# A change to a kernel

A Trainium2 kernel in Tile for eight cores. Each change is traced through the code before it is run; then its result is given, and at the end why.

## The inputs

From the reference program:

~~~python
kernel_name = 'mk_flamingo_gated_d1_seqx_r4_c3582e'
~~~

The reference program's inputs, by name, type and shape, before any split over the cores:

~~~text
x: bfloat16 [16, 256, 512]
ctx_1024: bfloat16 [16, 256, 256]
fside_BxSx2_0: bfloat16 [16, 256, 2]
g_xattn: bfloat16 [1]
g_ffn: bfloat16 [1]
L0_xattn_Wq: bfloat16 [512, 512]
L0_xattn_Wkv: bfloat16 [256, 1024]
L0_xattn_Wout: bfloat16 [512, 512]
L0_xattn_bout: bfloat16 [512]
L0_ffn_gate_w: bfloat16 [512, 8]
L0_ffn_up_w: bfloat16 [512, 2048]
L0_ffn_down_w: bfloat16 [2048, 512]
L0_ffn_expert_weight: bfloat16 [512, 512]
L0_ffn_ln_gamma: bfloat16 [512]
L0_ffn_ln_beta: bfloat16 [512]
~~~

## The kernel

This version passes the check below.

~~~python
import numpy as np
import ml_dtypes
import concourse.bass as bass
from concourse import mybir
from contextlib import ExitStack
BF = mybir.dt.bfloat16
F32 = mybir.dt.float32
ACT = mybir.ActivationFunctionType
OP = mybir.AluOpType
ENG = mybir.EngineType
NB = 2
NTOK = 256
EPS = 1e-5
def input_shard_spec():
    m = ("core_a", "core_b", "hbm")
    return {
        "x": (m, None, None),
        "ctx_1024": (m, None, None),
        "fside_BxSx2_0": (m, None, None),
    }
def _consts():
    cols = {}
    parts = []
    n = 0
    def put(name, a):
        nonlocal n
        a = np.asarray(a, np.float32)
        full = np.zeros((128, a.shape[1]), np.float32)
        full[: a.shape[0]] = a
        cols[name] = (n, n + a.shape[1])
        parts.append(full)
        n += a.shape[1]
    d = np.arange(128)
    put("ident", np.eye(128))
    freq = 10000.0 ** (-np.arange(4) / 4.0)
    f = np.zeros((2, 128))
    for i in range(128):
        r = i % 16
        f[r // 8, i] = freq[(r % 8) // 2] / (2 * np.pi) * (-1.0 if r % 2 == 0 else 1.0)
    rows = []
    rest = f.copy()
    for _ in range(3):
        h = rest.astype(ml_dtypes.bfloat16).astype(np.float64)
        rows.append(h)
        rest = rest - h
    fs = np.concatenate(rows + [np.zeros((2, 128))], 0)
    fc = fs.copy()
    fc[6, :] = 0.25
    put("fsin", fs)
    put("fcos", fc)
    even = ((d // 16) % 2 == 0).astype(np.float32)
    put("mask", np.stack([even, 1 - even], 1))
    return np.concatenate(parts, 1).astype(ml_dtypes.bfloat16), cols
def kernel(tc, ins, outs):
    nc = tc.nc
    out = outs[0]
    cdata, cc_ = _consts()
    cdram = nc.inline_tensor(cdata, name="consts_d")
    NCOL = cdata.shape[1]
    groups = [list(range(8))]
    with ExitStack() as st:
        P1 = st.enter_context(tc.tile_pool(name="one", bufs=1))
        PW = st.enter_context(tc.tile_pool(name="work", bufs=2))
        PP = st.enter_context(tc.tile_pool(name="probs", bufs=4))
        PS_L = st.enter_context(tc.tile_pool(name="psl", bufs=2, space=bass.MemoryType.PSUM))
        PS_M = st.enter_context(tc.tile_pool(name="psm", bufs=3, space=bass.MemoryType.PSUM))
        PS_1 = st.enter_context(tc.tile_pool(name="ps1", bufs=1, space=bass.MemoryType.PSUM))
        cst = P1.tile([128, NCOL], BF, name="cst")
        x = [P1.tile([128, 2, 512], BF, name=f"x{b}") for b in range(NB)]
        cx = [P1.tile([128, 2, 256], BF, name=f"cx{b}") for b in range(NB)]
        pos = P1.tile([128, NB, 2, 2], BF, name="pos")
        wq = P1.tile([128, 4, 512], BF, name="wq")
        wk = P1.tile([128, 2, 512], BF, name="wk")
        wv = P1.tile([128, 2, 512], BF, name="wv")
        wo = P1.tile([128, 4, 512], BF, name="wo")
        we = P1.tile([128, 4, 512], BF, name="we")
        wg = P1.tile([128, 4, 8], BF, name="wg")
        wu = [P1.tile([128, 4, 1024], BF, name=f"wu{i}") for i in range(2)]
        wd = [P1.tile([128, 8, 512], BF, name=f"wd{i}") for i in range(2)]
        gx = P1.tile([128, 1], BF, name="gx")
        gf = P1.tile([128, 1], BF, name="gf")
        bo = P1.tile([128, 512], BF, name="bo")
        gam = P1.tile([128, 512], BF, name="gam")
        bet = P1.tile([128, 512], BF, name="bet")
        def bc(ap):
            return ap.unsqueeze(0).to_broadcast([128] + list(ap.shape))
        def rows(ap):
            return ap.rearrange("(k p) n -> p k n", p=128)
        ld = nc.sync.dma_start
        kvv = rows(ins["L0_xattn_Wkv"])
        ld(out=cx[0][:], in_=rows(ins["ctx_1024"][0]))
        ld(out=x[0][:], in_=rows(ins["x"][0]))
        nc.scalar.dma_start(out=pos[:], in_=ins["fside_BxSx2_0"].rearrange("b (t p) d -> p b t d", p=128))
        nc.scalar.dma_start(out=cst[:], in_=cdram[:, :])
        ld(out=wk[:], in_=kvv[:, :, 0:512])
        ld(out=wq[:], in_=rows(ins["L0_xattn_Wq"]))
        ld(out=wv[:], in_=kvv[:, :, 512:1024])
        ld(out=cx[1][:], in_=rows(ins["ctx_1024"][1]))
        ld(out=x[1][:], in_=rows(ins["x"][1]))
        ld(out=gx[:], in_=bc(ins["g_xattn"][:]))
        ld(out=bo[:], in_=bc(ins["L0_xattn_bout"][:]))
        ld(out=wo[:], in_=rows(ins["L0_xattn_Wout"]))
        ld(out=wg[:], in_=rows(ins["L0_ffn_gate_w"]))
        ld(out=we[:], in_=rows(ins["L0_ffn_expert_weight"]))
        upv = rows(ins["L0_ffn_up_w"])
        dnv = rows(ins["L0_ffn_down_w"])
        for i in range(2):
            ld(out=wu[i][:], in_=upv[:, :, i * 1024:(i + 1) * 1024])
        ld(out=gf[:], in_=bc(ins["g_ffn"][:]))
        ld(out=gam[:], in_=bc(ins["L0_ffn_ln_gamma"][:]))
        ld(out=bet[:], in_=bc(ins["L0_ffn_ln_beta"][:]))
        for i in range(2):
            ld(out=wd[i][:], in_=dnv[:, 8 * i:8 * i + 8])
        def C(name):
            a, b = cc_[name]
            return cst[:, a:b]
        ident = C("ident")
        maskf = P1.tile([128, 2], F32, name="maskf")
        mhalf = P1.tile([128, 8], F32, name="mhalf")
        nc.gpsimd.memset(mhalf[:], -0.5)
        pos8 = P1.tile([128, NB, 2, 8], BF, name="pos8")
        nc.gpsimd.memset(pos8[:], 1.0)
        Va = P1.tile([128, NB, 2, 32, 17], BF, name="Va")
        nc.gpsimd.memset(Va[:, :, :, :, 16:17], 1.0)
        wqs = P1.tile([128, 4, 512], BF, name="wqs")
        wks = P1.tile([128, 2, 512], BF, name="wks")
        sint = P1.tile([128, NB, NTOK], BF, name="sint")
        cost = P1.tile([128, NB, NTOK], BF, name="cost")
        posT = P1.tile([8, NB * NTOK], BF, name="posT")
        MAGIC = 12582912.0
        xnT = P1.tile([128, NB, 4, NTOK], BF, name="xnT")
        cT = P1.tile([128, NB, 2, NTOK], BF, name="cT")
        QT = P1.tile([128, NB, 4, NTOK], BF, name="QT")
        KM = P1.tile([128, NB, 4, 2, NTOK], BF, name="KM")
        aT = P1.tile([128, NB, 4, NTOK], BF, name="aT")
        x2 = P1.tile([128, NB, 2, 512], F32, name="x2")
        xnT2 = P1.tile([128, NB, 4, NTOK], BF, name="xnT2")
        ysend = P1.tile([128, NB, 2, 512], BF, name="ysend")
        hT = P1.tile([128, 16, NTOK], BF, name="hT")
        recv = [[P1.tile([128, 8, 512], BF, name=f"recv{b}{t}") for t in range(2)] for b in range(NB)]
        tgx = P1.tile([128, 1], F32, name="tgx")
        tgf = P1.tile([128, 1], F32, name="tgf")
        gamt = P1.tile([128, 512], BF, name="gamt")
        bett = P1.tile([128, 512], F32, name="bett")
        bot = P1.tile([128, 512], F32, name="bot")
        vcopy = nc.vector.tensor_copy
        def acopy(o, i):
            nc.scalar.activation(o, i, ACT.Copy)
        def mmtile(shape, dt, name):
            return PS_M.tile(shape, dt, name=name, tag="mm")
        def swap(dst, src):
            for c in range(2):
                nc.gpsimd.tensor_copy(dst.rearrange("p k (i c) -> p k i c", c=2)[:, :, :, c],
                                      src.rearrange("p k (i c) -> p k i c", c=2)[:, :, :, 1 - c])
        def tables():
            for i in range(3):
                vcopy(pos8[:, :, :, 2 * i:2 * i + 2], pos[:])
            pp = mmtile([8, NB, 2, 128], BF, "pp")
            for b in range(NB):
                for t in range(2):
                    nc.tensor.transpose(pp[:, b, t, :], pos8[:, b, t, :], ident)
            vcopy(posT[:], pp[:].rearrange("p b t c -> p (b t c)"))
            for fn, tab in (("fcos", cost), ("fsin", sint)):
                tp = mmtile([128, NB * NTOK], F32, "tp")
                nc.tensor.matmul(tp[:], C(fn)[0:8, :], posT[:], start=True, stop=True)
                rn = PW.tile([128, NB * NTOK], F32, name="rn", tag="fw")
                nc.vector.tensor_scalar(rn[:], tp[:], MAGIC, MAGIC, OP.add, OP.subtract)
                rr = PW.tile([128, NB * NTOK], F32, name="rr", tag="fy")
                nc.vector.tensor_tensor(rr[:], tp[:], rn[:], OP.subtract)
                nc.scalar.activation(tab[:].rearrange("p b n -> p (b n)"), rr[:], ACT.Sin, scale=6.2831845)
        def layernorm_stats(src, nt, tag):
            st_ = PW.tile([128, nt, 6], F32, name="st", tag=tag + "st")
            mv = PW.tile([128, nt, 2], F32, name="mv", tag=tag + "mv")
            for t in range(nt):
                nc.vector.bn_stats(st_[:, t, :], src(t))
                nc.vector.bn_aggr(mv[:, t, :], st_[:, t, :])
            ve = PW.tile([128, nt], F32, name="ve", tag=tag + "ve")
            rs = PW.tile([128, nt], F32, name="rs", tag=tag + "rs")
            nc.gpsimd.tensor_scalar(ve[:], mv[:, :, 1], EPS, None, OP.add)
            nc.gpsimd.tensor_tensor(rs[:], ve[:], mhalf[:, 0:nt], OP.pow)
            return mv, rs
        def transposes(dst, src, n, cp):
            tp_ = mmtile([128, n, 128], BF, "tp_")
            for k in range(n):
                nc.tensor.transpose(tp_[:, k, :], src[:, k * 128:(k + 1) * 128], ident)
            cp(dst, tp_[:])
        def ctx_front(b):
            tp_ = mmtile([128, 2, NTOK], BF, "tpc")
            for t in range(2):
                for k in range(2):
                    nc.tensor.transpose(tp_[:, k, t * 128:(t + 1) * 128], cx[b][:, t, k * 128:(k + 1) * 128], ident)
            acopy(cT[:, b], tp_[:])
        fr = {}
        def x_stats(b):
            mv, rs = layernorm_stats(lambda t: x[b][:, t, :], 2, "l1")
            fr[b] = []
            for t in range(2):
                xn = PW.tile([128, 512], BF, name="xn")
                nc.vector.tensor_scalar(xn[:], x[b][:, t, :], mv[:, t, 0:1], rs[:, t:t + 1], OP.subtract, OP.mult)
                fr[b].append(xn)
        def x_front(b, t):
            transposes(xnT[:, b, :, t * 128:(t + 1) * 128], fr[b][t], 4, vcopy)
        def rope(wa, wb, nk, rhs, b, t):
            pr = mmtile([128, 2, NTOK], F32, "pr")
            for w_, o in ((wa, 0), (wb, 1)):
                for k in range(nk):
                    nc.tensor.matmul(pr[:, o, :], w_[:, k, t * 128:(t + 1) * 128], rhs[:, b, k, :],
                                     start=(k == 0), stop=(k == nk - 1))
            t1 = PW.tile([128, NTOK], BF, name="t1")
            t2 = PW.tile([128, NTOK], BF, name="t2")
            nc.vector.tensor_tensor(t1[:], pr[:, 0, :], cost[:, b, :], OP.mult)
            nc.vector.tensor_tensor(t2[:], pr[:, 1, :], sint[:, b, :], OP.mult)
            return t1, t2
        def k_proj(b, t):
            t1, t2 = rope(wk, wks, 2, cT, b, t)
            kk = PW.tile([128, NTOK], BF, name="kk")
            nc.vector.tensor_tensor(kk[:], t1[:], t2[:], OP.add)
            for e in range(2):
                nc.vector.tensor_scalar(KM[:, b, t, e, :], kk[:], maskf[:, e:e + 1], None, OP.mult)
        def q_proj(b, t):
            t1, t2 = rope(wq, wqs, 4, xnT, b, t)
            nc.vector.tensor_tensor(QT[:, b, t, :], t1[:], t2[:], OP.add)
        def v_proj(b, kt):
            pv = mmtile([128, 512], F32, "pv")
            for k in range(2):
                nc.tensor.matmul(pv[:], cT[:, b, k, kt * 128:(kt + 1) * 128], wv[:, k, :], start=(k == 0), stop=(k == 1))
            acopy(Va[:, b, kt, :, 0:16], pv[:].rearrange("p (h c) -> p h c", c=16))
        U_ps = {}
        an_ = {}
        def scores(b, t, e):
            lg = [PS_L.tile([128, 2, 2, NTOK], F32, name="lg", tag="lg") for _ in range(2)]
            for kt in range(2):
                for j in range(4):
                    r = slice(32 * j, 32 * j + 32)
                    nc.tensor.matmul(lg[j // 2][:, j % 2, kt, :], KM[r, b, t, e, kt * 128:(kt + 1) * 128], QT[r, b, t, :],
                                     start=True, stop=True, tile_position=(32 * j, 0))
            prs = []
            for jp in range(2):
                pr = PP.tile([128, 2, 2, NTOK], BF, name="pr_", tag="P")
                nc.scalar.activation(pr[:], lg[jp][:], ACT.Exp, scale=0.25)
                prs.append(pr)
            return prs
        def weigh(b, t, e, prs):
            if e == 0:
                U_ps[b, t] = PS_1.tile([128, 2, 8, 17], F32, name="U", tag="U")
            U = U_ps[b, t]
            for j in range(4):
                hh = 2 * j + e
                for qt in range(2):
                    for kt in range(2):
                        nc.tensor.matmul(U[:, qt, hh, :], prs[j // 2][:, j % 2, kt, qt * 128:(qt + 1) * 128],
                                         Va[:, b, kt, 8 * t + hh, :], start=(kt == 0), stop=(kt == 1),
                                         skip_group_check=True)
            if e == 1:
                R = PW.tile([128, 2, 8], F32, name="R")
                nc.vector.reciprocal(R[:], U[:, :, :, 16])
                an = PW.tile([128, 2, 8, 16], BF, name="an")
                nc.vector.tensor_tensor(an[:], U[:, :, :, 0:16], R[:].unsqueeze(3).to_broadcast([128, 2, 8, 16]), OP.mult)
                an_[b, t] = an
        def attn_T(b, t):
            tp_ = mmtile([128, NTOK], BF, "tpa")
            for qt in range(2):
                nc.tensor.transpose(tp_[:, qt * 128:(qt + 1) * 128], an_[b, t][:, qt].rearrange("p h c -> p (h c)"), ident)
            vcopy(aT[:, b, t, :], tp_[:])
        def prep(b):
            for t in range(2):
                nc.gpsimd.tensor_tensor(x2[:, b, t, :], x[b][:, t, :], bot[:], OP.add)
        def out_proj(b, t):
            po = mmtile([128, 512], F32, "po")
            for k in range(4):
                nc.tensor.matmul(po[:], aT[:, b, k, t * 128:(t + 1) * 128], wo[:, k, :], start=(k == 0), stop=(k == 3))
            nc.vector.scalar_tensor_tensor(x2[:, b, t, :], po[:], tgx[:, 0:1], x2[:, b, t, :], OP.mult, OP.add)
            mv, rs = layernorm_stats(lambda _: x2[:, b, t, :], 1, "l2")
            xn = PW.tile([128, 512], BF, name="xn2")
            nc.vector.tensor_scalar(xn[:], x2[:, b, t, :], mv[:, 0, 0:1], rs[:, 0:1], OP.subtract, OP.mult)
            fr[b, t] = xn
        def mid(b, t):
            transposes(xnT2[:, b, :, t * 128:(t + 1) * 128], fr[b, t], 4, vcopy)
            nc.gpsimd.tensor_tensor(x2[:, b, t, :], x2[:, b, t, :], bett[:], OP.add)
        Es = {}
        def expert(b, t):
            tk = slice(t * 128, (t + 1) * 128)
            pg = mmtile([128, 8], F32, "pg")
            for k in range(4):
                nc.tensor.matmul(pg[:], xnT2[:, b, k, tk], wg[:, k, :], start=(k == 0), stop=(k == 3))
            m8 = PW.tile([128, 8], F32, name="m8")
            nc.vector.max(m8[:], pg[:])
            s2 = PW.tile([128, 1], F32, name="s2")
            nc.vector.tensor_tensor(s2[:], m8[:, 0:1], m8[:, 1:2], OP.add)
            pe = mmtile([128, 512], F32, "pe")
            for k in range(4):
                nc.tensor.matmul(pe[:], xnT2[:, b, k, tk], we[:, k, :], start=(k == 0), stop=(k == 3))
            es = PW.tile([128, 512], F32, name="es", tag="fw")
            nc.scalar.activation(es[:], pe[:], ACT.Copy, scale=s2[:, 0:1])
            Es[b, t] = es
        def up(b, m2):
            ph = mmtile([128, 2, NTOK], F32, "ph")
            for mm in range(2):
                m = 2 * m2 + mm
                for k in range(4):
                    nc.tensor.matmul(ph[:, mm, :], wu[m // 8][:, k, (m % 8) * 128:(m % 8 + 1) * 128], xnT2[:, b, k, :],
                                     start=(k == 0), stop=(k == 3))
            r = PW.tile([128, 2, NTOK], BF, name="r")
            if b == 0:
                nc.vector.tensor_scalar(r[:], ph[:], 0.0, None, OP.max)
                nc.gpsimd.tensor_tensor(hT[:, 2 * m2:2 * m2 + 2, :], r[:], r[:], OP.mult)
            else:
                nc.scalar.activation(r[:], ph[:], ACT.Relu)
                nc.vector.tensor_tensor(hT[:, 2 * m2:2 * m2 + 2, :], r[:], r[:], OP.mult)
        pd_ = {}
        def down(b, t, part):
            if part == 0:
                pd_[b, t] = mmtile([128, 512], F32, "pd")
            pd = pd_[b, t]
            for k in range(8 * part, 8 * part + 8):
                nc.tensor.matmul(pd[:], hT[:, k, t * 128:(t + 1) * 128], wd[k // 8][:, k % 8, :],
                                 start=(k == 0), stop=(k == 15))
            if part == 0:
                return
            y = PW.tile([128, 512], F32, name="y", tag="fy")
            nc.vector.tensor_tensor(y[:], pd[:], Es[b, t][:], OP.add)
            mv, rs = layernorm_stats(lambda _: y[:], 1, "l3")
            yn = PW.tile([128, 512], BF, name="yn")
            nc.vector.tensor_scalar(yn[:], y[:], mv[:, 0, 0:1], rs[:, 0:1], OP.subtract, OP.mult)
            y2 = PW.tile([128, 512], BF, name="y2")
            nc.vector.tensor_tensor(y2[:], yn[:], gamt[:], OP.mult)
            nc.vector.tensor_tensor(ysend[:, b, t, :], y2[:], x2[:, b, t, :], OP.add)
        def send(b, t):
            rv = recv[b][t]
            with tc.collective(replica_groups=groups, shared_outs=[rv[:]], sems=1) as cc:
                (rs_,) = cc.sems
                inc = cc.remote_dma_broadcast_einops(rv[:], ysend[:, b, t, :], remote_sem=rs_, repeat="R p f -> S p R f")
                cc.wait_inc(rs_, inc, acquire=[rv[:]])
            ov = out.rearrange("(r b) (t p) d -> b t p r d", b=NB, p=128)
            nc.sync.dma_start(out=ov[b, t], in_=rv[:])
        with tc.manual_schedule(engines={ENG.PE}):
            swap(wks[:], wk[:])
            swap(wqs[:], wq[:])
            vcopy(maskf[:], C("mask"))
            tables()
            ctx_front(0)
            x_stats(0)
            k_proj(0, 0)
            x_front(0, 0)
            x_front(0, 1)
            q_proj(0, 0)
            nc.scalar.activation(tgx[:], gx[:], ACT.Tanh)
            nc.scalar.activation(tgf[:], gf[:], ACT.Tanh)
            nc.gpsimd.tensor_scalar(bot[:], bo[:], tgx[:, 0:1], None, OP.mult)
            prep(0)
            nc.gpsimd.tensor_scalar(gamt[:], gam[:], tgf[:, 0:1], None, OP.mult)
            nc.gpsimd.tensor_scalar(bett[:], bet[:], tgf[:, 0:1], None, OP.mult)
            prep(1)
            def attention(b, fill):
                prev = None
                for s in range(8):
                    t, e = s // 2, s % 2
                    prs = scores(b, t, e)
                    if prev is not None:
                        weigh(b, *prev)
                    for f in fill[s]:
                        f()
                    if prev is not None and prev[1] == 1:
                        attn_T(b, prev[0])
                    prev = (t, e, prs)
                weigh(b, *prev)
            L = lambda f, *a: (lambda: f(*a))
            fill0 = [
                [L(v_proj, 0, 0), L(v_proj, 0, 1), L(k_proj, 0, 1)],
                [L(q_proj, 0, 1), L(ctx_front, 1)],
                [L(k_proj, 0, 2), L(x_stats, 1), L(q_proj, 0, 2)],
                [L(k_proj, 0, 3), L(q_proj, 0, 3)],
                [L(x_front, 1, 0), L(x_front, 1, 1), L(k_proj, 1, 0)],
                [L(q_proj, 1, 0), L(v_proj, 1, 0), L(v_proj, 1, 1)],
                [L(k_proj, 1, 1), L(q_proj, 1, 1)],
                [L(k_proj, 1, 2), L(q_proj, 1, 2)],
            ]
            attention(0, fill0)
            fill1 = [
                [L(attn_T, 0, 3), L(k_proj, 1, 3), L(q_proj, 1, 3)],
                [L(out_proj, 0, 0), L(out_proj, 0, 1)],
                [L(mid, 0, 0), L(mid, 0, 1), L(up, 0, 0)],
                [L(up, 0, 1), L(up, 0, 2)],
                [L(up, 0, 3), L(up, 0, 4)],
                [L(up, 0, 5), L(up, 0, 6)],
                [L(up, 0, 7), L(expert, 0, 0)],
                [L(expert, 0, 1), L(down, 0, 0, 0)],
            ]
            attention(1, fill1)
            attn_T(1, 3)
            down(0, 0, 1)
            send(0, 0)
            out_proj(1, 0)
            out_proj(1, 1)
            down(0, 1, 0)
            down(0, 1, 1)
            send(0, 1)
            mid(1, 0)
            mid(1, 1)
            for m2 in range(8):
                up(1, m2)
            expert(1, 0)
            expert(1, 1)
            down(1, 0, 0)
            down(1, 0, 1)
            send(1, 0)
            down(1, 1, 0)
            down(1, 1, 1)
            send(1, 1)
~~~

## The check

Each version is built for the chip and then run in the instruction-level simulator with its race detector on. The run must end, and the outputs must be finite and agree with the reference within bounds. A version can fail by a data race, a semaphore race, a deadlock, NaN or inf, wrong values, a read of memory that it has not written, or a refusal by the build. The simulator fills memory that was never written with NaN and refuses most reads of bytes that still belong to an earlier tile. Tile gives a tile its slot at its first write; tiles of one tag take their slots in the order in which the code first writes them, while other ready work may be reordered; a deadlock over slots is found when the kernel is built.

## Change 1, to the kernel above

~~~diff
--- before.py
+++ after.py
@@ -225,6 +225,65 @@
             for k in range(2):
                 nc.tensor.matmul(pv[:], cT[:, b, k, kt * 128:(kt + 1) * 128], wv[:, k, :], start=(k == 0), stop=(k == 1))
             acopy(Va[:, b, kt, :, 0:16], pv[:].rearrange("p (h c) -> p h c", c=16))
+        Rall = P1.tile([128, NB, 4, 2, 8], F32, name="Rall")
+        ones1 = P1.tile([128, 1], BF, name="ones1")
+        nc.gpsimd.memset(ones1[:], 1.0)
+        LO, HI = 2.0 ** -64, 2.0 ** 64
+        def guard_flag(b):
+            Rb = Rall[:, b].rearrange("p t q h -> p (t q h)")
+            c = PW.tile([128, 64], F32, name="gc")
+            nc.vector.tensor_scalar(c[:], Rb, LO, HI, OP.max, OP.min)
+            bad = PW.tile([128, 64], BF, name="gbad")
+            bs = PW.tile([128, 1], F32, name="gbs")
+            nc.vector.scalar_tensor_tensor(bad[:], c[:], 1.0, Rb, OP.mult, OP.not_equal, accum_out=bs[:])
+            bb = PW.tile([128, 1], BF, name="gbb")
+            vcopy(bb[:], bs[:])
+            pf = mmtile([1, 1], F32, "pf")
+            nc.tensor.matmul(pf[:], bb[:], ones1[:], start=True, stop=True)
+            fl = PW.tile([1, 1], mybir.dt.int32, name="gfl")
+            vcopy(fl[:], pf[:])
+            return fl
+        def guard(b, fl):
+            rv = nc.values_load(fl[0:1, 0:1], engines=(ENG.PE, ENG.Activation, ENG.DVE, ENG.Pool, ENG.SP), min_val=0, max_val=8192)
+            with tc.If(rv > 0):
+                with tc.For_i(0, 4, 1) as t:
+                    qf = PW.tile([128, NTOK], BF, name="qf", tag="qf")
+                    vcopy(qf[:], QT[:, b, bass.ds(t, 1), :].rearrange("p o n -> p (o n)"))
+                    kf = PW.tile([128, 2, NTOK], BF, name="kf", tag="kf")
+                    vcopy(kf[:], KM[:, b, bass.ds(t, 1), :, :].rearrange("p o e n -> p (o e) n"))
+                    vf = PW.tile([128, 2, 8, 17], BF, name="vf", tag="vf")
+                    vcopy(vf[:], Va[:, b, :, bass.ds(t * 8, 8), :])
+                    for qt in range(2):
+                        qs = slice(qt * 128, qt * 128 + 128)
+                        U = mmtile([128, 8, 17], F32, "Uf")
+                        for hh in range(8):
+                            j, e = hh // 2, hh % 2
+                            r = slice(32 * j, 32 * j + 32)
+                            ps = mmtile([128, NTOK], F32, "fs")
+                            nc.tensor.matmul(ps[:], qf[r, qs], kf[r, e, :],
+                                             start=True, stop=True, tile_position=(32 * j, 0))
+                            mx = PW.tile([128, 1], F32, name="fmx")
+                            nc.vector.tensor_reduce(mx[:], ps[:], mybir.AxisListType.X, OP.max)
+                            nm = PW.tile([128, 1], F32, name="fnm")
+                            nc.vector.tensor_scalar(nm[:], mx[:], -0.25, None, OP.mult)
+                            pr = PW.tile([128, NTOK], BF, name="fpr", tag="fpr")
+                            nc.scalar.activation(pr[:], ps[:], ACT.Exp, bias=nm[:], scale=0.25)
+                            pt = mmtile([128, 2, 128], BF, "fpt")
+                            for kt in range(2):
+                                nc.tensor.transpose(pt[:, kt, :], pr[:, kt * 128:kt * 128 + 128], ident)
+                            ptc = PW.tile([128, 2, 128], BF, name="fptc", tag="fptc")
+                            vcopy(ptc[:], pt[:])
+                            for kt in range(2):
+                                nc.tensor.matmul(U[:, hh, :], ptc[:, kt, :],
+                                                 vf[:, kt, hh, :],
+                                                 start=(kt == 0), stop=(kt == 1), skip_group_check=True)
+                        R = PW.tile([128, 8], F32, name="fR")
+                        nc.vector.reciprocal(R[:], U[:, :, 16])
+                        an = PW.tile([128, 8, 16], BF, name="fan")
+                        nc.vector.tensor_tensor(an[:], U[:, :, 0:16], R[:].unsqueeze(2).to_broadcast([128, 8, 16]), OP.mult)
+                        tp_ = mmtile([128, 128], BF, "ftp")
+                        nc.tensor.transpose(tp_[:], an[:].rearrange("p h c -> p (h c)"), ident)
+                        vcopy(aT[:, b, bass.ds(t, 1), qs].rearrange('p o n -> p (o n)'), tp_[:])
         U_ps = {}
         an_ = {}
         def scores(b, t, e):
@@ -252,10 +311,10 @@
                                          Va[:, b, kt, 8 * t + hh, :], start=(kt == 0), stop=(kt == 1),
                                          skip_group_check=True)
             if e == 1:
-                R = PW.tile([128, 2, 8], F32, name="R")
-                nc.vector.reciprocal(R[:], U[:, :, :, 16])
+                R = Rall[:, b, t]
+                nc.vector.reciprocal(R, U[:, :, :, 16])
                 an = PW.tile([128, 2, 8, 16], BF, name="an")
-                nc.vector.tensor_tensor(an[:], U[:, :, :, 0:16], R[:].unsqueeze(3).to_broadcast([128, 2, 8, 16]), OP.mult)
+                nc.vector.tensor_tensor(an[:], U[:, :, :, 0:16], R.unsqueeze(3).to_broadcast([128, 2, 8, 16]), OP.mult)
                 an_[b, t] = an
         def attn_T(b, t):
             tp_ = mmtile([128, NTOK], BF, "tpa")
@@ -376,18 +435,22 @@
                 [L(k_proj, 1, 2), L(q_proj, 1, 2)],
             ]
             attention(0, fill0)
+            FL = []
             fill1 = [
-                [L(attn_T, 0, 3), L(k_proj, 1, 3), L(q_proj, 1, 3)],
-                [L(out_proj, 0, 0), L(out_proj, 0, 1)],
+                [L(attn_T, 0, 3), L(k_proj, 1, 3), L(q_proj, 1, 3), lambda: FL.append(guard_flag(0))],
+                [lambda: guard(0, FL[0]), L(out_proj, 0, 0), L(out_proj, 0, 1)],
                 [L(mid, 0, 0), L(mid, 0, 1), L(up, 0, 0)],
                 [L(up, 0, 1), L(up, 0, 2)],
                 [L(up, 0, 3), L(up, 0, 4)],
                 [L(up, 0, 5), L(up, 0, 6)],
                 [L(up, 0, 7), L(expert, 0, 0)],
-                [L(expert, 0, 1), L(down, 0, 0, 0)],
+                [L(expert, 0, 1)],
             ]
             attention(1, fill1)
             attn_T(1, 3)
+            FL.append(guard_flag(1))
+            guard(1, FL[1])
+            down(0, 0, 0)
             down(0, 0, 1)
             send(0, 0)
             out_proj(1, 0)
~~~

### Trace

1. The hunks in order.
 - Hunk 1 adds `Rall` [128,2,4,2,8] F32 and `ones1` in pool `one`. It adds `guard_flag`, with `gc`, `gbad`, `gbs`, `gbb`, `gfl` in `work` and `pf` in PSUM tag "mm". It adds `guard`, a `values_load`, an `If` and a four-trip `For_i`, with "mm" tiles `Uf`, `fs`, `fpt`, `ftp` and new `work` tags.
 - Hunk 2 replaces `work` tile `R` in `weigh` by `Rall[:, b, t]`.
 - Hunk 3 adds the flag and guard calls to `fill1` and after `attn_T(1, 3)`. It moves `down(0, 0, 0)` from the last fill to after `guard(1, FL[1])`.

2. Writers of `Rall`. `weigh` runs `nc.vector.reciprocal(R, U[:, :, :, 16])` when `e == 1`. U sliced is [128,2,8] and `Rall[:, b, t]` is [128,2,8]. For b=0 the four t values fill 4·2·8 = 64 columns. Is t=3 written before `guard_flag(0)` reads all 64? `attention(0)` closes with `weigh(b, *prev)` at (3,1), and `guard_flag(0)` comes later, in fill 0 of attention(1). For b=1 the final weigh also precedes `FL.append(guard_flag(1))`. Tile sees the same tile and makes the edge. Every byte has a writer.

3. The arithmetic of the flag. `c` is R clamped to [2^-64, 2^64], then `c*1.0 not_equal Rb` gives 0 or 1 with an F32 `accum_out`. A normal R gives c equal to R exactly, because max and min return an operand. `bs` lies between 0 and 64, and BF holds those integers exactly. The matmul of `bb` [128,1] with `ones1` [128,1] gives [1,1] in PSUM; K=128, M=1, N=1. The sum is at most 8192, which matches `max_val=8192`. `gbad` in BF is never read; the accumulator is F32. `ones1` is written by a GpSimd memset to SBUF, which is legal, and its one reader follows it in the code.

4. Reading the flag. `fl` is an int32 SBUF tile written by `vcopy(fl[:], pf[:])` on VectorE, one PSUM input. `values_load` reads `fl[0:1, 0:1]` on five engines. `FL[0]` is appended in fill 0 and used in fill 1, so the lambda finds it; `FL[1]` is appended directly before its use. `gfl` has two slots and is allocated twice, so neither flag displaces the other.

5. PSUM banks. PS_L has two tiles of 2·2·256·4 = 4096 bytes, four banks; PS_M has three; PS_1 has one: eight, unchanged. Can the guarded body stall on three "mm" slots? First trip, qt=0: `Uf` takes one at the first weighted matmul, after the first `fs` and `fpt` have been written, so head 0 holds `fs`, `fpt`, then `Uf`. `fs` is released after the Exp, before `fpt` is consumed. Head 1: `Uf` is held, `fs` and `fpt` use the other two. Head 7 is the same. `ftp` comes after the last read of `Uf` or beside it with two slots free. The need never exceeds three.

6. Does an "mm" tile from outside stay open across an `If`? At guard(0), `attn_T(0,3)`, `k_proj`, `q_proj` and `pf` have all been written and have their readers in code before it. At guard(1) the old order would have left `pd` of (0,0) open with half its accumulation, leaving two slots for three tiles. Hunk 3 moves part 0 below the guard, so `pd` is first written afterwards. The PS_1 tile U of (1,0) is open across guard(0), in its own bank and tag; its `e=1` matmuls follow. The guarded code does not touch that bank. No cycle over slots appears.

7. Effects of the `down` move. `down(0,0,0)` reads `hT` and `wd`; `hT` is next written by `up(1, 0)`, well after `down(0,1,1)`. `Es` for (0,0) and (0,1) hold both "fw" slots until the two downs; nothing between them allocates "fw", since the guard uses other tags. "fy" is first taken by `y` after the guard. Values are unchanged.

8. Guard arithmetic, should the branch run. `qf` [128,256] is `QT[:, b, t]`, `kf` is [128,2,256], `vf` [128,2,8,17] takes heads 8t to 8t+7. Trip t=3 reads heads 24 to 31 of 32, in bounds. Head hh uses j=hh//2, e=hh%2, matching `hh = 2*j + e` in `weigh`. The scores come out [query, key], K=32, `tile_position=(32*j, 0)` matching r. The Exp bias is -0.25·max, so the sums are at least 1. The transposes restore [key, query] for the weighted matmul. `aT` receives [128,128] at columns qs, the layout `attn_T` writes.

9. Accumulation flags in `Uf`. The start matmul for head hh clears the bank's bits, as the Trainium skill's PSUM page describes. Is another group open then? Heads run in sequence with kt=0 then kt=1, so each group has finished and its data stays. This one closes. `fs` matmuls of different row tiles go to separate tiles in separate banks or are separated by the Exp's release.

10. Dynamic offsets. Only VectorE copies use `bass.ds(t, 1)`; the PE reads static `qf`, `kf`, `vf`. Outputs with dynamic offsets are SBUF, not narrow PSUM writes. GpSimd touches no PSUM in the new lines.

11. `aT` ordering. `attn_T(0,3)` writes before guard(0), and `out_proj(0,0)` comes after it in the same fill. For b=1, `attn_T(1,3)` precedes and `out_proj(1,0)` follows. Whether the branch is taken or not, `aT` holds written data.

12. SBUF space. Pool `one` is about 158,080 bytes, `work` about 23,616, `probs` 8,192: near 189,900. New: `Rall` 512, `ones1` 32, and about 3,936·2 for the new `work` tags, near 198,300. The usable space is about 208 KiB, so there are some 14 KB to spare.

13. Is the branch near collectives? All four `send` calls follow guard(1), and each sends data that `down` computes behind it on the ordered PE, so none of this core's data sends straddles an `If`. Weight loads may be in flight at guard(0); their consumers keep their own waits. How the builder places a loop inside an `If` under `manual_schedule` is not printed.

14. Weighing. No write without a reader's edge, no slot cycle and no illegal operand was found. The riskiest access is the guarded body on three "mm" slots, closed by placing `down(0, 0, 0)` after `guard(1, FL[1])`. With ordinary logits the flag is zero and the outputs stay as before. The forecast is a pass, with the remaining doubt on control flow inside the manual schedule.

Verdict before the run: it passes the check (chance of passing: 72 in 100).

### Result

The version passed the check.

## Why change 1 passed

A near version deadlocked:

~~~text
concourse.bass_interp.DeadlockException: Deadlock detected!
Tile fs_1594 (needed by I-1574, BassTileConditionalBlock from kernel.py::248) is waiting for a slot of tag 'mm' of pool 'psm' (bufs=3); only 1 of that tag's slots is held (by pd_1517), but this control-flow block can't start until as many are free as its body uses.
If the tiles on a line above must be live at the same time, raise bufs= for their tag or give some of them another tag.
Core 0, ins I-1849, InstMatmult from kernel.py::375 deadlocked waiting for instruction I-1574, BassTileConditionalBlock from kernel.py::248 to start in instruction I-1849
[cut]
~~~

From that version to this one:

~~~diff
--- before.py
+++ after.py
@@ -445,5 +445,5 @@
                 [L(up, 0, 5), L(up, 0, 6)],
                 [L(up, 0, 7), L(expert, 0, 0)],
-                [L(expert, 0, 1), L(down, 0, 0, 0)],
+                [L(expert, 0, 1)],
             ]
             attention(1, fill1)
@@ -451,4 +451,5 @@
             FL.append(guard_flag(1))
             guard(1, FL[1])
+            down(0, 0, 0)
             down(0, 0, 1)
             send(0, 0)
~~~

The place most likely to break was `guard(1, FL[1])`, whose conditional body writes `Uf`, `fs`, `fpt` and `ftp` under tag "mm" of pool `psm`, with `bufs=3`. The message gives the rule: a control-flow block "can't start until as many are free as its body uses". The message shows the block unable to start with two of three slots free, so the block needs all three to start.

In the near version `down(0, 0, 0)` stood in the last fill of `attention(1, fill1)`. It writes `pd` and leaves it open, because part 0 returns before `y` reads the tile. The message names `pd_1517` as the only holder. `pd` is freed only after `down(0, 0, 1)`, which the code places after the guard; PE is under `tc.manual_schedule(engines={ENG.PE})`, so its order stays as written. The block waits for `pd`'s slot, and the matmuls that would free it stand behind the block.

In this version `down(0, 0, 0)` follows `guard(1, FL[1])`, directly before `down(0, 0, 1)`, so no "mm" tile has to stay open across that block. At `guard(0, FL[0])` the earlier "mm" tiles, `pf` among them, already have their readers before it. `U` lies in another pool.

On a chip. No chip run of this version is shown, and a pass in the simulator leaves that open.

The trace in hindsight. The forecast was right, and by the cause that decides the case: step 6 asked whether an "mm" tile stays open across an `If` and named the moved `down`.

Step 6's "leaving two slots for three tiles" agrees with the message: one of three held.

Step 7 is right about "fw": the two `es` tiles of `expert(0, 0)` and `expert(0, 1)` fill the tag, and the next ones come in `expert(1, 0)`, after both downs. Its words that "fy" is first taken by `y` hold only for what follows the guard, because `rr` in `tables` takes that tag earlier; `rr` has its reader there, so nothing depends on it.

Step 8's heads 24 to 31 at t=3 recount correctly. Step 13 left the builder's placing of the loop open; the pass settles that it builds. Whether the branch body was executed is not shown, so the pass does not confirm its values.

To carry over. When a conditional block with its own PSUM tiles is added under a manually ordered engine, count the slots its body uses per tag and check that as many are free beside any tile of that tag left open across the block with its closing instructions placed after it.
